# A change to a kernel

A Trainium2 kernel in raw Bass. Each change is traced through the code before it is run; then its result is given, and at the end why.

## The inputs

The reference program's inputs, by name, type and shape:

~~~text
x: float32 [64, 256, 256]
ctx_1024: float32 [64, 77, 256]
mask_BxSxS2_ik0: int32 [64, 256, 77]
g_xattn: float32 [1]
g_ffn: float32 [1]
L0_xattn_W: float32 [256, 256]
L0_xattn_b: float32 [256]
L0_ffn_weight: float32 [256, 256]
~~~

## The kernel

This version passes the check below.

~~~python
from contextlib import ExitStack
import concourse.bass as bass
from concourse import mybir
F32 = mybir.dt.float32
F32R = mybir.dt.float32r
I32 = mybir.dt.int32
ALU = mybir.AluOpType
ACT = mybir.ActivationFunctionType
AX = mybir.AxisListType
P = 128
R = 4
EPS = 1e-5
NEG = -1e9
DMA = 16
def flamingo_block(nc: bass.Bass, x: bass.AP, ctx: bass.AP, mask: bass.AP, g_xattn: bass.AP,
                   g_ffn: bass.AP, w_q: bass.AP, b_q: bass.AP, w_ffn: bass.AP, out: bass.AP):
    NB, S, D = x.shape
    K = ctx.shape[1]
    T = S // P
    C = D // P
    assert T == 2 and C == 2 and K <= P and NB % R == 0 and R * K <= 512 and T * D <= 512
    x_rows = x.rearrange("b (p j) d -> b p j d", j=T)
    out_rows = out.rearrange("b (p j) d -> b p j d", j=T)
    mask_rows = mask.rearrange("b (p j) k -> b p j k", j=T)
    ctx_keys = ctx.rearrange("b k d -> k b d")
    with ExitStack() as stack:
        def sb(name, shape, dt=F32):
            return stack.enter_context(nc.sbuf_tensor(name, shape, dt))
        def ps(name, shape):
            return stack.enter_context(nc.psum_tensor(name, shape, F32))
        def sem(name):
            return stack.enter_context(nc.semaphore(name))
        ident = sb("ident", [P, P])
        wq_raw = sb("wq_raw", [P, C, D])
        wq_c = sb("wq_c", [P, C, D])
        wf_raw = sb("wf_raw", [P, C, D])
        wf_pos = sb("wf_pos", [P, C, D])
        wf_sign = sb("wf_sign", [P, C, D])
        wf_c = sb("wf_c", [P, C, D])
        wf_t = sb("wf_t", [P, C, D], F32R)
        row_sum = sb("row_sum", [P, 2 * C])
        row_mean = sb("row_mean", [P, 2 * C])
        bq_col = sb("bq_col", [P, C])
        g_raw = sb("g_raw", [P, 2])
        g_tanh = sb("g_tanh", [P, 2])
        gate_attn = sb("gate_attn", [P, T])
        gate_ffn = sb("gate_ffn", [P, T])
        minus_half = sb("minus_half", [P, T])
        eps = sb("eps", [P, T])
        x_in = sb("x_in", [P, R, T, D])
        mask_in = sb("mask_in", [P, R, T, K], I32)
        ctx_v = sb("ctx_v", [K, R, D])
        ctx_q = sb("ctx_q", [K, R, D])
        ctx_t = sb("ctx_t", [P, C, R, K])
        m_sb = sb("m_sb", [P, C, R, K])
        nb_ctx = sb("nb_ctx", [K, R])
        xs = sb("xs", [P, 2, T, D])
        x_t = sb("x_t", [P, 2, C, S])
        l_t = sb("l_t", [K, 2, S])
        neg_mask = sb("neg_mask", [P, 2, T, K])
        neg_l = sb("neg_l", [P, 2, T, K])
        neg_max = sb("neg_max", [P, R, T])
        prob = sb("prob", [P, 2, T, K])
        prob_sum = sb("prob_sum", [P, R, T])
        recip = sb("recip", [P, R, T])
        c1 = sb("c1", [P, R, T])
        p_t = sb("p_t", [K, 2, S])
        x1 = sb("x1", [P, R, T, D])
        x1_hi = sb("x1_hi", [P, 2, C, S], F32R)
        x1_lo = sb("x1_lo", [P, 2, C, S], F32R)
        st1 = sb("st1", [P, 2, T, 6])
        mv1 = sb("mv1", [P, R, T, 2])
        ve1 = sb("ve1", [P, R, T])
        rstd1 = sb("rstd1", [P, R, T])
        st2 = sb("st2", [P, 2, T, 6])
        mv2 = sb("mv2", [P, R, T, 2])
        ve2 = sb("ve2", [P, R, T])
        rstd2 = sb("rstd2", [P, R, T])
        c2 = sb("c2", [P, R, T])
        y = sb("y", [P, R, T, D])
        xt_ps = ps("xt_ps", [P, C, S])
        ctx_ps = ps("ctx_ps", [P, 512])
        lt_ps = ps("lt_ps", [P, 512])
        row_ps = ps("row_ps", [P, 512])
        pt_ps = ps("pt_ps", [P, 512])
        pv_ps = ps("pv_ps", [P, T, D])
        x1t_ps = ps("x1t_ps", [P, C, S])
        ffn_ps = ps("ffn_ps", [P, T, D])
        const_loaded = sem("const_loaded")
        ident_ready = sem("ident_ready")
        half_ready = sem("half_ready")
        gate_ready = sem("gate_ready")
        tanh_ready = sem("tanh_ready")
        prep_step = sem("prep_step")
        wq_ready = sem("wq_ready")
        wf_ready = sem("wf_ready")
        wft_psum = sem("wft_psum")
        wft_ready = sem("wft_ready")
        x_loaded = [sem(f"x_loaded{r}") for r in range(R)]
        mask_loaded = [sem(f"mask_loaded{r}") for r in range(R)]
        ctxv_loaded = [sem(f"ctxv_loaded{r}") for r in range(R)]
        ctxq_loaded = sem("ctxq_loaded")
        y_stored = [sem(f"y_stored{r}") for r in range(R)]
        stats1_part = sem("stats1_part")
        stats1_done = sem("stats1_done")
        ve1_done = sem("ve1_done")
        rstd1_done = sem("rstd1_done")
        xs_done = sem("xs_done")
        negmask_done = sem("negmask_done")
        xt_psum = sem("xt_psum")
        xt_done = sem("xt_done")
        lt_psum = sem("lt_psum")
        lt_done = sem("lt_done")
        row_psum = sem("row_psum")
        logits_done = sem("logits_done")
        exp_done = sem("exp_done")
        pt_psum = sem("pt_psum")
        pt_done = sem("pt_done")
        recip_done = sem("recip_done")
        c1_done = sem("c1_done")
        pv_psum = sem("pv_psum")
        x1_done = sem("x1_done")
        stats2_part = sem("stats2_part")
        stats2_done = sem("stats2_done")
        ve2_done = sem("ve2_done")
        rstd2_done = sem("rstd2_done")
        c2_done = sem("c2_done")
        x1t_psum = sem("x1t_psum")
        hi_done = sem("hi_done")
        lo_done = sem("lo_done")
        ffn_psum = sem("ffn_psum")
        y_done = sem("y_done")
        ctx_psum = sem("ctx_psum")
        ctx_done = sem("ctx_done")
        def at_least(eng, s, value):
            if not isinstance(value, int) or value > 0:
                eng.wait_ge(s, value)
        def landed(t0, n):
            return t0 * (DMA // R) + DMA * (n // R + 1)
        def exists(t0, n):
            return not isinstance(t0, int) or 0 <= t0 + n < NB
        FIRST = R
        LAST = NB - R
        END = NB + 3
        def pipeline(eng, slot):
            for t in range(FIRST):
                slot(t - t % R, t % R)
            with eng.Fori(FIRST // R, LAST // R) as group:
                for r in range(R):
                    slot(group * R, r)
            for t in range(LAST, END):
                slot(t - t % R, t % R)
        block = stack.enter_context(nc.Block())
        @block.sync
        def _(sp):
            def load(t0, n):
                i = n % R
                sp.dma_start(x_in[:, i], x_rows[t0 + n]).then_inc(x_loaded[i], DMA)
                sp.dma_start(mask_in[:, i], mask_rows[t0 + n]).then_inc(mask_loaded[i], DMA)
                sp.dma_start(ctx_v[:, i], ctx_keys[:, t0 + n]).then_inc(ctxv_loaded[i], DMA)
            sp.dma_start(ctx_q[:], ctx_keys[:, 0:R]).then_inc(ctxq_loaded, DMA)
            sp.dma_start(wq_raw[:], w_q.rearrange("(c p) i -> p c i", c=C)).then_inc(const_loaded, DMA)
            sp.dma_start(x_in[:, 0], x_rows[0]).then_inc(x_loaded[0], DMA)
            sp.dma_start(bq_col[:], b_q.rearrange("(c p) -> p c", c=C),
                         allow_slow_non_contiguous=True).then_inc(const_loaded, DMA)
            sp.dma_start(g_raw[:, 0:1], g_xattn.partition_broadcast(P)).then_inc(const_loaded, DMA)
            sp.dma_start(g_raw[:, 1:2], g_ffn.partition_broadcast(P)).then_inc(const_loaded, DMA)
            sp.dma_start(wf_raw[:], w_ffn.rearrange("(c p) i -> p c i", c=C)).then_inc(const_loaded, DMA)
            sp.dma_start(mask_in[:, 0], mask_rows[0]).then_inc(mask_loaded[0], DMA)
            sp.dma_start(ctx_v[:, 0], ctx_keys[:, 0]).then_inc(ctxv_loaded[0], DMA)
            for n in range(1, R - 1):
                load(0, n)
            def slot(t0, r):
                t = t0 + r
                if r == 0 and exists(t0, R):
                    sp.wait_ge(ctx_psum, t + 2)
                    sp.dma_start(ctx_q[:], ctx_keys[:, bass.ds(t0 + R, R)]).then_inc(ctxq_loaded, DMA)
                if exists(t0, r - 3):
                    i = (r - 3) % R
                    at_least(sp, y_done, t - 2)
                    sp.dma_start(out_rows[t - 3], y[:, i]).then_inc(y_stored[i], DMA)
                if exists(t0, r + 3):
                    at_least(sp, x1_done, t)
                    at_least(sp, pv_psum, t)
                    at_least(sp, negmask_done, t)
                    load(t0, r + 3)
            pipeline(sp, slot)
            for i in range(R):
                sp.wait_ge(y_stored[i], DMA * (NB // R))
        @block.gpsimd
        def _(pool):
            pool.memset(ident[:], 0.0).then_inc(ident_ready, 1)
            pool.memset(minus_half[:], -0.5).then_inc(half_ready, 1)
            pool.memset(eps[:], EPS).then_inc(half_ready, 1)
            pool.wait_ge(ident_ready, 1)
            pool.affine_select(out=ident[:], in_=ident[:], compare_op=ALU.not_equal, fill=1.0, base=0,
                               pattern=[[-1, P]], channel_multiplier=1).then_inc(ident_ready, 1)
            pool.wait_ge(half_ready, 2)
            def add_eps(mv, ve, i, k, stats, ve_done):
                pool.wait_ge(stats, k)
                pool.tensor_tensor(ve[:, i], mv[:, i, :, 1], eps[:], ALU.add).then_inc(ve_done, 1)
            def power(ve, res, i, k, ve_done, res_done):
                pool.wait_ge(ve_done, k)
                pool.tensor_tensor(res[:, i], ve[:, i], minus_half[:], ALU.pow).then_inc(res_done, 1)
            def negmask(n):
                pool.tensor_scalar(neg_mask[:, n % 2], mask_in[:, n % R], -1.0, NEG, ALU.add,
                                   ALU.mult).then_inc(negmask_done, 1)
            add_eps(mv1, ve1, 0, 1, stats1_done, ve1_done)
            power(ve1, rstd1, 0, 1, ve1_done, rstd1_done)
            add_eps(mv1, ve1, 1, 2, stats1_done, ve1_done)
            power(ve1, rstd1, 1, 2, ve1_done, rstd1_done)
            pool.wait_ge(mask_loaded[0], DMA)
            negmask(0)
            pool.wait_ge(gate_ready, 2)
            def slot(t0, r):
                t = t0 + r
                if exists(t0, r + 1):
                    at_least(pool, logits_done, t)
                    pool.wait_ge(mask_loaded[(r + 1) % R], landed(t0, r + 1))
                if exists(t0, r + 1) and exists(t0, r - 1):
                    add_eps(mv1, ve1, (r + 1) % R, t + 2, stats1_done, ve1_done)
                if exists(t0, r + 1):
                    negmask(r + 1)
                if exists(t0, r + 1) and exists(t0, r - 1):
                    power(ve1, rstd1, (r + 1) % R, t + 2, ve1_done, rstd1_done)
                if exists(t0, r - 2):
                    i = (r - 2) % R
                    add_eps(mv2, ve2, i, t - 1, stats2_done, ve2_done)
                    power(ve2, rstd2, i, t - 1, ve2_done, rstd2_done)
                    pool.wait_ge(rstd2_done, t - 1)
                    pool.tensor_tensor(c2[:, i], rstd2[:, i], gate_ffn[:], ALU.mult).then_inc(c2_done, 1)
            pipeline(pool, slot)
        @block.scalar
        def _(act):
            def scale_rows(t0, n):
                i = n % R
                act.wait_ge(rstd1_done, t0 + n + 1)
                act.wait_ge(x_loaded[i], landed(t0, n))
                at_least(act, xt_psum, t0 + n - 1)
                for j in range(T):
                    ins = act.activation(xs[:, n % 2, j], x_in[:, i, j], ACT.Copy,
                                         scale=rstd1[:, i, j:j + 1])
                ins.then_inc(xs_done, 1)
            def keys_step(half, count):
                act.wait_ge(ctx_psum, count)
                act.activation(ctx_t[:, :, 2 * half:2 * half + 2, :],
                               ctx_ps[:, 0:C * 2 * K].rearrange("p (c b k) -> p c b k", c=C, b=2),
                               ACT.Copy).then_inc(ctx_done, 1)
            def m_step(c, count):
                act.wait_ge(ctx_psum, count)
                if c == 0:
                    act.activation(nb_ctx[:], ctx_ps[0:K, R * K:R * K + R], ACT.Copy, scale=-1.0)
                act.activation(m_sb[:, c], ctx_ps[:, 0:R * K].rearrange("p (b k) -> p b k", b=R),
                               ACT.Copy).then_inc(ctx_done, 1)
            act.wait_ge(const_loaded, 5 * DMA)
            act.activation(g_tanh[:], g_raw[:], ACT.Tanh).then_inc(tanh_ready, 1)
            keys_step(0, 1)
            keys_step(1, 2)
            m_step(0, 3)
            scale_rows(0, 0)
            act.wait_ge(wft_psum, 1)
            act.activation(wf_t[:], ffn_ps[:], ACT.Copy).then_inc(wft_ready, 1)
            def slot(t0, r):
                t = t0 + r
                if exists(t0, r):
                    act.wait_ge(xt_psum, t + 1)
                    at_least(act, lt_psum, t - 1)
                    act.activation(x_t[:, r % 2], xt_ps[:], ACT.Copy).then_inc(xt_done, 1)
                if r == 0 and exists(t0, r):
                    m_step(1, t + 4)
                if r in (1, 2) and exists(t0, R):
                    keys_step(r - 1, t + 4)
                if exists(t0, r - 1):
                    act.wait_ge(pt_psum, t)
                    at_least(act, pv_psum, t - 2)
                    act.activation(p_t[:, (r - 1) % 2], pt_ps[0:K, 0:S], ACT.Copy).then_inc(pt_done, 1)
                if exists(t0, r - 2):
                    act.wait_ge(x1t_psum, t - 1)
                    at_least(act, ffn_psum, t - 3)
                    act.activation(x1_hi[:, r % 2], x1t_ps[:], ACT.Copy).then_inc(hi_done, 1)
                if exists(t0, r):
                    act.wait_ge(lt_psum, t + 1)
                    at_least(act, row_psum, t - 1)
                    act.activation(l_t[:, r % 2], lt_ps[0:K, 0:S], ACT.Identity, scale=-1.0,
                                   bias=nb_ctx[:, r:r + 1]).then_inc(lt_done, 1)
                if exists(t0, r + 1):
                    scale_rows(t0, r + 1)
                if r == 3 and exists(t0, R):
                    m_step(0, t + 4)
                if exists(t0, r):
                    act.wait_ge(logits_done, t + 1)
                    at_least(act, pt_psum, t - 1)
                    for j in range(T):
                        ins = act.activation(prob[:, r % 2, j], neg_l[:, r % 2, j], ACT.Exp, scale=-1.0,
                                             bias=neg_max[:, r, j:j + 1],
                                             accum_out=prob_sum[:, r, j:j + 1])
                    ins.then_inc(exp_done, 1)
            pipeline(act, slot)
        @block.vector
        def _(dve):
            def moments(src, st, i, n, part):
                for j in range(T):
                    ins = dve.bn_stats(st[:, n % 2, j], src[:, i, j])
                ins.then_inc(part, 1)
            def combine(st, mv, i, n, done):
                for j in range(T):
                    ins = dve.bn_aggr(mv[:, i, j], st[:, n % 2, j])
                ins.then_inc(done, 1)
            def stats1(n):
                dve.wait_ge(x_loaded[n], DMA)
                moments(x_in, st1, n, n, stats1_part)
                dve.wait_ge(stats1_part, n + 1)
                combine(st1, mv1, n, n, stats1_done)
            step = [0]
            def prepared(ins):
                step[0] += 1
                ins.then_inc(prep_step, 1)
                return step[0]
            dve.wait_ge(const_loaded, 5 * DMA)
            dve.wait_ge(prep_step, prepared(dve.tensor_reduce(row_sum[:, 0:C], wq_raw[:], AX.X, ALU.add)))
            dve.wait_ge(prep_step, prepared(dve.tensor_scalar(row_mean[:, 0:C], row_sum[:, 0:C], 1.0 / D,
                                                              None, ALU.mult)))
            for c in range(C):
                ins = dve.tensor_scalar(wq_c[:, c], wq_raw[:, c], row_mean[:, c:c + 1], None, ALU.subtract)
            ins.then_inc(wq_ready, 1)
            stats1(0)
            stats1(1)
            dve.wait_ge(prep_step, prepared(dve.tensor_scalar(wf_pos[:], wf_raw[:], 0.0, None, ALU.is_gt)))
            dve.wait_ge(prep_step, prepared(dve.tensor_scalar(wf_sign[:], wf_raw[:], 0.0, None, ALU.is_lt)))
            dve.wait_ge(prep_step, prepared(dve.tensor_tensor(wf_sign[:], wf_pos[:], wf_sign[:],
                                                              ALU.subtract)))
            dve.wait_ge(prep_step, prepared(dve.tensor_reduce(row_sum[:, C:2 * C], wf_sign[:], AX.X, ALU.add)))
            dve.wait_ge(prep_step, prepared(dve.tensor_scalar(row_mean[:, C:2 * C], row_sum[:, C:2 * C],
                                                              1.0 / D, None, ALU.mult)))
            for c in range(C):
                ins = dve.tensor_scalar(wf_c[:, c], wf_sign[:, c], row_mean[:, C + c:C + c + 1], None,
                                        ALU.subtract)
            ins.then_inc(wf_ready, 1)
            dve.wait_ge(tanh_ready, 1)
            for j in range(T):
                dve.tensor_copy(gate_attn[:, j:j + 1], g_tanh[:, 0:1])
                ins = dve.tensor_copy(gate_ffn[:, j:j + 1], g_tanh[:, 1:2])
                ins.then_inc(gate_ready, 1)
            def slot(t0, r):
                t = t0 + r
                if exists(t0, r + 1) and exists(t0, r - 1):
                    dve.wait_ge(stats1_part, t + 2)
                if exists(t0, r - 3):
                    i = (r - 3) % R
                    dve.wait_ge(ffn_psum, t - 2)
                    dve.wait_ge(c2_done, t - 2)
                    if exists(t0, r - 7):
                        dve.wait_ge(y_stored[i], landed(t0, r - 7))
                    for j in range(T):
                        ins = dve.scalar_tensor_tensor(out=y[:, i, j], in0=ffn_ps[:, j],
                                                       scalar=c2[:, i, j:j + 1], in1=x1[:, i, j],
                                                       op0=ALU.mult, op1=ALU.add)
                    ins.then_inc(y_done, 1)
                if exists(t0, r + 1) and exists(t0, r - 1):
                    combine(st1, mv1, (r + 1) % R, r + 1, stats1_done)
                if exists(t0, r - 2):
                    dve.wait_ge(x1_done, t - 1)
                    moments(x1, st2, (r - 2) % R, r, stats2_part)
                if exists(t0, r - 1):
                    i = (r - 1) % R
                    dve.wait_ge(exp_done, t)
                    dve.reciprocal(recip[:, i], prob_sum[:, i]).then_inc(recip_done, 1)
                if exists(t0, r - 2):
                    dve.wait_ge(stats2_part, t - 1)
                    dve.wait_ge(hi_done, t - 1)
                    dve.tensor_tensor(x1_lo[:, r % 2], x1t_ps[:], x1_hi[:, r % 2].bitcast(F32),
                                      ALU.subtract).then_inc(lo_done, 1)
                    combine(st2, mv2, (r - 2) % R, r, stats2_done)
                if exists(t0, r):
                    dve.wait_ge(row_psum, t + 1)
                    dve.wait_ge(negmask_done, t + 1)
                    at_least(dve, exp_done, t - 1)
                if exists(t0, r - 1):
                    i = (r - 1) % R
                    dve.wait_ge(recip_done, t)
                    dve.tensor_tensor(c1[:, i], recip[:, i], gate_attn[:], ALU.mult).then_inc(c1_done, 1)
                if exists(t0, r):
                    for j in range(T):
                        ins = dve.tensor_tensor_reduce(out=neg_l[:, r % 2, j],
                                                       in0=row_ps[:, j * K:(j + 1) * K],
                                                       in1=neg_mask[:, r % 2, j], scale=1.0, scalar=3.0e38,
                                                       op0=ALU.add, op1=ALU.min,
                                                       accum_out=neg_max[:, r, j:j + 1])
                    ins.then_inc(logits_done, 1)
                if exists(t0, r - 1):
                    i = (r - 1) % R
                    dve.wait_ge(pv_psum, t)
                    dve.wait_ge(c1_done, t)
                    for j in range(T):
                        ins = dve.scalar_tensor_tensor(out=x1[:, i, j], in0=pv_ps[:, j],
                                                       scalar=c1[:, i, j:j + 1], in1=x_in[:, i, j],
                                                       op0=ALU.mult, op1=ALU.add)
                    ins.then_inc(x1_done, 1)
                if exists(t0, r + 2):
                    dve.wait_ge(x_loaded[(r + 2) % R], landed(t0, r + 2))
                    moments(x_in, st1, (r + 2) % R, r, stats1_part)
            pipeline(dve, slot)
        @block.tensor
        def _(pe):
            def keys_step(half, count):
                at_least(pe, ctx_done, count - 1)
                for c in range(C):
                    for b in range(2):
                        at = (c * 2 + b) * K
                        ins = pe.transpose(ctx_ps[:, at:at + K],
                                           ctx_q[:, 2 * half + b, c * P:(c + 1) * P], ident[0:K, 0:K])
                ins.then_inc(ctx_psum, 1)
            def m_step(c, count):
                pe.wait_ge(ctx_done, count - 1)
                if c == 0:
                    for b in range(R):
                        for o in range(C):
                            pe.matmul(ctx_ps[0:K, R * K + b:R * K + b + 1], ctx_t[:, o, b],
                                      bq_col[:, o:o + 1], start=(o == 0), stop=(o == C - 1))
                for o in range(C):
                    ins = pe.matmul(ctx_ps[:, 0:R * K], wq_c[:, o, c * P:(c + 1) * P],
                                    ctx_t[:, o].rearrange("p b k -> p (b k)"),
                                    start=(o == 0), stop=(o == C - 1))
                ins.then_inc(ctx_psum, 1)
            pe.wait_ge(ident_ready, 2)
            pe.wait_ge(ctxq_loaded, DMA)
            keys_step(0, 1)
            keys_step(1, 2)
            pe.wait_ge(const_loaded, 5 * DMA)
            pe.wait_ge(wq_ready, 1)
            m_step(0, 3)
            pe.wait_ge(wf_ready, 1)
            for i in range(C):
                for o in range(C):
                    ins = pe.transpose(ffn_ps[:, i, o * P:(o + 1) * P], wf_c[:, o, i * P:(i + 1) * P],
                                       ident[:])
            ins.then_inc(wft_psum, 1)
            pe.wait_ge(wft_ready, 1)
            def slot(t0, r):
                t = t0 + r
                if exists(t0, r):
                    pe.wait_ge(xs_done, t + 1)
                    at_least(pe, xt_done, t)
                    for c in range(C):
                        for j in range(T):
                            ins = pe.transpose(xt_ps[:, c, j * P:(j + 1) * P],
                                               xs[:, r % 2, j, c * P:(c + 1) * P], ident[:])
                    ins.then_inc(xt_psum, 1)
                if r == 0 and exists(t0, r):
                    m_step(1, t + 4)
                if r in (1, 2) and exists(t0, R):
                    pe.wait_ge(ctxq_loaded, landed(t0, R))
                    keys_step(r - 1, t + 4)
                if exists(t0, r - 1):
                    pe.wait_ge(exp_done, t)
                    at_least(pe, pt_done, t - 1)
                    for j in range(T):
                        ins = pe.transpose(pt_ps[0:K, j * P:(j + 1) * P], prob[:, (r - 1) % 2, j], ident[:])
                    ins.then_inc(pt_psum, 1)
                if exists(t0, r - 2):
                    pe.wait_ge(x1_done, t - 1)
                    at_least(pe, lo_done, t - 2)
                    for c in range(C):
                        for j in range(T):
                            ins = pe.transpose(x1t_ps[:, c, j * P:(j + 1) * P],
                                               x1[:, (r - 2) % R, j, c * P:(c + 1) * P], ident[:])
                    ins.then_inc(x1t_psum, 1)
                if exists(t0, r):
                    pe.wait_ge(xt_done, t + 1)
                    if r == 0:
                        pe.wait_ge(ctx_done, t + 4)
                    at_least(pe, lt_done, t)
                    for c in range(C):
                        ins = pe.matmul(lt_ps[0:K, 0:S], m_sb[:, c, r], x_t[:, r % 2, c],
                                        start=(c == 0), stop=(c == C - 1))
                    ins.then_inc(lt_psum, 1)
                if exists(t0, r - 1):
                    i = (r - 1) % R
                    pe.wait_ge(pt_done, t)
                    pe.wait_ge(ctxv_loaded[i], landed(t0, r - 1))
                    at_least(pe, x1_done, t - 1)
                    for j in range(T):
                        ins = pe.matmul(pv_ps[:, j], p_t[:, (r - 1) % 2, j * P:(j + 1) * P], ctx_v[:, i],
                                        start=True, stop=True)
                    ins.then_inc(pv_psum, 1)
                if exists(t0, r):
                    pe.wait_ge(lt_done, t + 1)
                    at_least(pe, logits_done, t)
                    for j in range(T):
                        ins = pe.transpose(row_ps[:, j * K:(j + 1) * K], l_t[:, r % 2, j * P:(j + 1) * P],
                                           ident[0:K, 0:K])
                    ins.then_inc(row_psum, 1)
                if r == 3 and exists(t0, R):
                    m_step(0, t + 4)
                if exists(t0, r - 2):
                    pe.wait_ge(lo_done, t - 1)
                    at_least(pe, y_done, t - 2)
                    for j in range(T):
                        for n, part in enumerate((x1_hi, x1_lo)):
                            for c in range(C):
                                ins = pe.matmul(ffn_ps[:, j], part[:, r % 2, c, j * P:(j + 1) * P],
                                                wf_t[:, c], start=(n == 0 and c == 0),
                                                stop=(n == 1 and c == C - 1))
                    ins.then_inc(ffn_psum, 1)
            pipeline(pe, slot)
_INS = ["x", "ctx_1024", "mask_BxSxS2_ik0", "g_xattn", "g_ffn", "L0_xattn_W", "L0_xattn_b", "L0_ffn_weight"]
def kernel(**inputs):
    import numpy as _np
    import concourse.bacc as _bacc
    from concourse import mybir as _mybir
    from concourse.bass_utils import run_bass_kernel_spmd as _run
    nc = _bacc.Bacc("TRN2", target_bir_lowering=False, num_devices=1)
    arrays, args = {}, []
    for name in _INS:
        a = _np.ascontiguousarray(inputs[name])
        arrays[f"in_{name}_dram"] = a
        args.append(nc.dram_tensor(f"in_{name}_dram", a.shape, _mybir.dt.from_np(a.dtype), kind="ExternalInput").ap())
    out = nc.dram_tensor("out_0_dram", inputs["x"].shape, _mybir.dt.float32, kind="ExternalOutput").ap()
    flamingo_block(nc, *args, out)
    r = _run(nc, [arrays], core_ids=[0])
    return r.results[0]["out_0_dram"]
~~~

## The check

Each version is built for the chip and then run in the instruction-level simulator with its race detector on. The run must end, and the outputs must be finite and agree with the reference within bounds. A version can fail by a data race, a semaphore race, a deadlock, NaN or inf, wrong values, a read of memory that it has not written, or a refusal by the build. The simulator fills memory that was never written with NaN and refuses most reads of bytes that still belong to an earlier tile.

## Change 1, to the kernel above

~~~diff
--- before.py
+++ after.py
@@ -47,13 +47,13 @@
         gate_ffn = sb("gate_ffn", [P, T])
         minus_half = sb("minus_half", [P, T])
         eps = sb("eps", [P, T])
+        one = sb("one", [P, T])
         x_in = sb("x_in", [P, R, T, D])
         mask_in = sb("mask_in", [P, R, T, K], I32)
         ctx_v = sb("ctx_v", [K, R, D])
         ctx_q = sb("ctx_q", [K, R, D])
-        ctx_t = sb("ctx_t", [P, C, R, K])
+        ctx_t = sb("ctx_t", [P, C, 2, K])
         m_sb = sb("m_sb", [P, C, R, K])
-        nb_ctx = sb("nb_ctx", [K, R])
         xs = sb("xs", [P, 2, T, D])
         x_t = sb("x_t", [P, 2, C, S])
         l_t = sb("l_t", [K, 2, S])
@@ -72,11 +72,14 @@
         mv1 = sb("mv1", [P, R, T, 2])
         ve1 = sb("ve1", [P, R, T])
         rstd1 = sb("rstd1", [P, R, T])
+        mr1 = sb("mr1", [P, R, T])
+        shift1 = sb("shift1", [P, R, T])
         st2 = sb("st2", [P, 2, T, 6])
         mv2 = sb("mv2", [P, R, T, 2])
         ve2 = sb("ve2", [P, R, T])
         rstd2 = sb("rstd2", [P, R, T])
         c2 = sb("c2", [P, R, T])
+        ffn_scaled = sb("ffn_scaled", [P, 2, D])
         y = sb("y", [P, R, T, D])
         xt_ps = ps("xt_ps", [P, C, S])
         ctx_ps = ps("ctx_ps", [P, 512])
@@ -99,12 +102,14 @@
         x_loaded = [sem(f"x_loaded{r}") for r in range(R)]
         mask_loaded = [sem(f"mask_loaded{r}") for r in range(R)]
         ctxv_loaded = [sem(f"ctxv_loaded{r}") for r in range(R)]
-        ctxq_loaded = sem("ctxq_loaded")
+        ctxq_loaded = [sem(f"ctxq_loaded{h}") for h in range(R // 2)]
         y_stored = [sem(f"y_stored{r}") for r in range(R)]
         stats1_part = sem("stats1_part")
         stats1_done = sem("stats1_done")
         ve1_done = sem("ve1_done")
         rstd1_done = sem("rstd1_done")
+        mr1_done = sem("mr1_done")
+        shift1_done = sem("shift1_done")
         xs_done = sem("xs_done")
         negmask_done = sem("negmask_done")
         xt_psum = sem("xt_psum")
@@ -129,7 +134,9 @@
         hi_done = sem("hi_done")
         lo_done = sem("lo_done")
         ffn_psum = sem("ffn_psum")
+        ffn_scaled_done = sem("ffn_scaled_done")
         y_done = sem("y_done")
+        y_last_done = sem("y_last_done")
         ctx_psum = sem("ctx_psum")
         ctx_done = sem("ctx_done")
         def at_least(eng, s, value):
@@ -158,7 +165,7 @@
                 sp.dma_start(x_in[:, i], x_rows[t0 + n]).then_inc(x_loaded[i], DMA)
                 sp.dma_start(mask_in[:, i], mask_rows[t0 + n]).then_inc(mask_loaded[i], DMA)
                 sp.dma_start(ctx_v[:, i], ctx_keys[:, t0 + n]).then_inc(ctxv_loaded[i], DMA)
-            sp.dma_start(ctx_q[:], ctx_keys[:, 0:R]).then_inc(ctxq_loaded, DMA)
+            sp.dma_start(ctx_q[:, 0:2], ctx_keys[:, 0:2]).then_inc(ctxq_loaded[0], DMA)
             sp.dma_start(wq_raw[:], w_q.rearrange("(c p) i -> p c i", c=C)).then_inc(const_loaded, DMA)
             sp.dma_start(x_in[:, 0], x_rows[0]).then_inc(x_loaded[0], DMA)
             sp.dma_start(bq_col[:], b_q.rearrange("(c p) -> p c", c=C),
@@ -168,16 +175,19 @@
             sp.dma_start(wf_raw[:], w_ffn.rearrange("(c p) i -> p c i", c=C)).then_inc(const_loaded, DMA)
             sp.dma_start(mask_in[:, 0], mask_rows[0]).then_inc(mask_loaded[0], DMA)
             sp.dma_start(ctx_v[:, 0], ctx_keys[:, 0]).then_inc(ctxv_loaded[0], DMA)
-            for n in range(1, R - 1):
-                load(0, n)
+            load(0, 1)
+            sp.dma_start(ctx_q[:, 2:4], ctx_keys[:, 2:4]).then_inc(ctxq_loaded[1], DMA)
+            load(0, 2)
             def slot(t0, r):
                 t = t0 + r
-                if r == 0 and exists(t0, R):
-                    sp.wait_ge(ctx_psum, t + 2)
-                    sp.dma_start(ctx_q[:], ctx_keys[:, bass.ds(t0 + R, R)]).then_inc(ctxq_loaded, DMA)
+                if r % 2 == 0 and exists(t0, r + 4):
+                    sp.wait_ge(ctx_psum, 2 * t + 1)
+                    sp.dma_start(ctx_q[:, r:r + 2],
+                                 ctx_keys[:, bass.ds(t + 4, 2)]).then_inc(ctxq_loaded[r // 2], DMA)
                 if exists(t0, r - 3):
                     i = (r - 3) % R
                     at_least(sp, y_done, t - 2)
+                    at_least(sp, y_last_done, t - 2)
                     sp.dma_start(out_rows[t - 3], y[:, i]).then_inc(y_stored[i], DMA)
                 if exists(t0, r + 3):
                     at_least(sp, x1_done, t)
@@ -192,10 +202,11 @@
             pool.memset(ident[:], 0.0).then_inc(ident_ready, 1)
             pool.memset(minus_half[:], -0.5).then_inc(half_ready, 1)
             pool.memset(eps[:], EPS).then_inc(half_ready, 1)
+            pool.memset(one[:], 1.0).then_inc(half_ready, 1)
             pool.wait_ge(ident_ready, 1)
             pool.affine_select(out=ident[:], in_=ident[:], compare_op=ALU.not_equal, fill=1.0, base=0,
                                pattern=[[-1, P]], channel_multiplier=1).then_inc(ident_ready, 1)
-            pool.wait_ge(half_ready, 2)
+            pool.wait_ge(half_ready, 3)
             def add_eps(mv, ve, i, k, stats, ve_done):
                 pool.wait_ge(stats, k)
                 pool.tensor_tensor(ve[:, i], mv[:, i, :, 1], eps[:], ALU.add).then_inc(ve_done, 1)
@@ -205,27 +216,40 @@
             def negmask(n):
                 pool.tensor_scalar(neg_mask[:, n % 2], mask_in[:, n % R], -1.0, NEG, ALU.add,
                                    ALU.mult).then_inc(negmask_done, 1)
-            add_eps(mv1, ve1, 0, 1, stats1_done, ve1_done)
-            power(ve1, rstd1, 0, 1, ve1_done, rstd1_done)
-            add_eps(mv1, ve1, 1, 2, stats1_done, ve1_done)
-            power(ve1, rstd1, 1, 2, ve1_done, rstd1_done)
+            def shift(i, k):
+                pool.wait_ge(rstd1_done, k)
+                pool.tensor_tensor(mr1[:, i], mv1[:, i, :, 0], rstd1[:, i], ALU.mult).then_inc(mr1_done, 1)
+                pool.wait_ge(mr1_done, k)
+                pool.tensor_tensor(shift1[:, i], one[:], mr1[:, i], ALU.subtract).then_inc(shift1_done, 1)
+            for n in range(2):
+                add_eps(mv1, ve1, n, n + 1, stats1_done, ve1_done)
+                power(ve1, rstd1, n, n + 1, ve1_done, rstd1_done)
+                shift(n, n + 1)
             pool.wait_ge(mask_loaded[0], DMA)
             negmask(0)
             pool.wait_ge(gate_ready, 2)
             def slot(t0, r):
                 t = t0 + r
-                if exists(t0, r + 1):
-                    at_least(pool, logits_done, t)
-                    pool.wait_ge(mask_loaded[(r + 1) % R], landed(t0, r + 1))
                 if exists(t0, r + 1) and exists(t0, r - 1):
                     add_eps(mv1, ve1, (r + 1) % R, t + 2, stats1_done, ve1_done)
+                    power(ve1, rstd1, (r + 1) % R, t + 2, ve1_done, rstd1_done)
+                    shift((r + 1) % R, t + 2)
+                if exists(t0, r - 3):
+                    i = (r - 3) % R
+                    pool.wait_ge(ffn_scaled_done, t - 2)
+                    if exists(t0, r - 7):
+                        pool.wait_ge(y_stored[i], landed(t0, r - 7))
+                    pool.tensor_tensor(y[:, i, T - 1], ffn_scaled[:, (r - 3) % 2], x1[:, i, T - 1],
+                                       ALU.add).then_inc(y_last_done, 1)
+                if exists(t0, r + 1):
+                    pool.wait_ge(mask_loaded[(r + 1) % R], landed(t0, r + 1))
+                    at_least(pool, logits_done, t)
+                if exists(t0, r - 2):
+                    add_eps(mv2, ve2, (r - 2) % R, t - 1, stats2_done, ve2_done)
                 if exists(t0, r + 1):
                     negmask(r + 1)
-                if exists(t0, r + 1) and exists(t0, r - 1):
-                    power(ve1, rstd1, (r + 1) % R, t + 2, ve1_done, rstd1_done)
                 if exists(t0, r - 2):
                     i = (r - 2) % R
-                    add_eps(mv2, ve2, i, t - 1, stats2_done, ve2_done)
                     power(ve2, rstd2, i, t - 1, ve2_done, rstd2_done)
                     pool.wait_ge(rstd2_done, t - 1)
                     pool.tensor_tensor(c2[:, i], rstd2[:, i], gate_ffn[:], ALU.mult).then_inc(c2_done, 1)
@@ -234,29 +258,27 @@
         def _(act):
             def scale_rows(t0, n):
                 i = n % R
-                act.wait_ge(rstd1_done, t0 + n + 1)
+                act.wait_ge(shift1_done, t0 + n + 1)
                 act.wait_ge(x_loaded[i], landed(t0, n))
                 at_least(act, xt_psum, t0 + n - 1)
                 for j in range(T):
-                    ins = act.activation(xs[:, n % 2, j], x_in[:, i, j], ACT.Copy,
-                                         scale=rstd1[:, i, j:j + 1])
+                    ins = act.activation(xs[:, n % 2, j], x_in[:, i, j], ACT.Identity,
+                                         scale=rstd1[:, i, j:j + 1], bias=shift1[:, i, j:j + 1])
                 ins.then_inc(xs_done, 1)
-            def keys_step(half, count):
+            def keys_step(count):
                 act.wait_ge(ctx_psum, count)
-                act.activation(ctx_t[:, :, 2 * half:2 * half + 2, :],
-                               ctx_ps[:, 0:C * 2 * K].rearrange("p (c b k) -> p c b k", c=C, b=2),
+                act.activation(ctx_t[:], ctx_ps[:, 0:C * 2 * K].rearrange("p (c b k) -> p c b k", c=C, b=2),
                                ACT.Copy).then_inc(ctx_done, 1)
-            def m_step(c, count):
+            def m_step(c, pair, count):
                 act.wait_ge(ctx_psum, count)
-                if c == 0:
-                    act.activation(nb_ctx[:], ctx_ps[0:K, R * K:R * K + R], ACT.Copy, scale=-1.0)
-                act.activation(m_sb[:, c], ctx_ps[:, 0:R * K].rearrange("p (b k) -> p b k", b=R),
-                               ACT.Copy).then_inc(ctx_done, 1)
+                act.activation(m_sb[:, c, 2 * pair:2 * pair + 2],
+                               ctx_ps[:, 0:2 * K].rearrange("p (b k) -> p b k", b=2),
+                               ACT.Copy).then_inc(ctx_done, c + 1)
             act.wait_ge(const_loaded, 5 * DMA)
             act.activation(g_tanh[:], g_raw[:], ACT.Tanh).then_inc(tanh_ready, 1)
-            keys_step(0, 1)
-            keys_step(1, 2)
-            m_step(0, 3)
+            keys_step(1)
+            m_step(0, 0, 2)
+            m_step(1, 0, 4)
             scale_rows(0, 0)
             act.wait_ge(wft_psum, 1)
             act.activation(wf_t[:], ffn_ps[:], ACT.Copy).then_inc(wft_ready, 1)
@@ -266,10 +288,10 @@
                     act.wait_ge(xt_psum, t + 1)
                     at_least(act, lt_psum, t - 1)
                     act.activation(x_t[:, r % 2], xt_ps[:], ACT.Copy).then_inc(xt_done, 1)
-                if r == 0 and exists(t0, r):
-                    m_step(1, t + 4)
-                if r in (1, 2) and exists(t0, R):
-                    keys_step(r - 1, t + 4)
+                if r % 2 == 0 and exists(t0, r + 2):
+                    keys_step(2 * t + 5)
+                if r % 2 == 1 and exists(t0, r + 1):
+                    m_step(1, (r // 2 + 1) % 2, 2 * t + 6)
                 if exists(t0, r - 1):
                     act.wait_ge(pt_psum, t)
                     at_least(act, pv_psum, t - 2)
@@ -278,15 +300,21 @@
                     act.wait_ge(x1t_psum, t - 1)
                     at_least(act, ffn_psum, t - 3)
                     act.activation(x1_hi[:, r % 2], x1t_ps[:], ACT.Copy).then_inc(hi_done, 1)
+                if exists(t0, r - 3):
+                    act.wait_ge(c2_done, t - 2)
+                    act.wait_ge(ffn_psum, t - 2)
+                    at_least(act, y_last_done, t - 4)
+                    act.activation(ffn_scaled[:, (r - 3) % 2], ffn_ps[:, T - 1], ACT.Copy,
+                                   scale=c2[:, (r - 3) % R, T - 1:T]).then_inc(ffn_scaled_done, 1)
                 if exists(t0, r):
                     act.wait_ge(lt_psum, t + 1)
                     at_least(act, row_psum, t - 1)
-                    act.activation(l_t[:, r % 2], lt_ps[0:K, 0:S], ACT.Identity, scale=-1.0,
-                                   bias=nb_ctx[:, r:r + 1]).then_inc(lt_done, 1)
+                    act.activation(l_t[:, r % 2], lt_ps[0:K, 0:S], ACT.Copy,
+                                   scale=-1.0).then_inc(lt_done, 1)
                 if exists(t0, r + 1):
                     scale_rows(t0, r + 1)
-                if r == 3 and exists(t0, R):
-                    m_step(0, t + 4)
+                if r % 2 == 0 and exists(t0, r + 2):
+                    m_step(0, (r // 2 + 1) % 2, 2 * t + 6)
                 if exists(t0, r):
                     act.wait_ge(logits_done, t + 1)
                     at_least(act, pt_psum, t - 1)
@@ -318,6 +346,8 @@
                 return step[0]
             dve.wait_ge(const_loaded, 5 * DMA)
             dve.wait_ge(prep_step, prepared(dve.tensor_reduce(row_sum[:, 0:C], wq_raw[:], AX.X, ALU.add)))
+            dve.wait_ge(prep_step, prepared(dve.tensor_tensor(row_sum[:, 0:C], row_sum[:, 0:C], bq_col[:],
+                                                              ALU.subtract)))
             dve.wait_ge(prep_step, prepared(dve.tensor_scalar(row_mean[:, 0:C], row_sum[:, 0:C], 1.0 / D,
                                                               None, ALU.mult)))
             for c in range(C):
@@ -345,26 +375,25 @@
                 t = t0 + r
                 if exists(t0, r + 1) and exists(t0, r - 1):
                     dve.wait_ge(stats1_part, t + 2)
+                if exists(t0, r - 1):
+                    dve.wait_ge(exp_done, t)
+                    dve.reciprocal(recip[:, (r - 1) % R], prob_sum[:, (r - 1) % R]).then_inc(recip_done, 1)
+                if exists(t0, r + 1) and exists(t0, r - 1):
+                    combine(st1, mv1, (r + 1) % R, r + 1, stats1_done)
                 if exists(t0, r - 3):
                     i = (r - 3) % R
                     dve.wait_ge(ffn_psum, t - 2)
                     dve.wait_ge(c2_done, t - 2)
                     if exists(t0, r - 7):
                         dve.wait_ge(y_stored[i], landed(t0, r - 7))
-                    for j in range(T):
+                    for j in range(T - 1):
                         ins = dve.scalar_tensor_tensor(out=y[:, i, j], in0=ffn_ps[:, j],
                                                        scalar=c2[:, i, j:j + 1], in1=x1[:, i, j],
                                                        op0=ALU.mult, op1=ALU.add)
                     ins.then_inc(y_done, 1)
-                if exists(t0, r + 1) and exists(t0, r - 1):
-                    combine(st1, mv1, (r + 1) % R, r + 1, stats1_done)
                 if exists(t0, r - 2):
                     dve.wait_ge(x1_done, t - 1)
                     moments(x1, st2, (r - 2) % R, r, stats2_part)
-                if exists(t0, r - 1):
-                    i = (r - 1) % R
-                    dve.wait_ge(exp_done, t)
-                    dve.reciprocal(recip[:, i], prob_sum[:, i]).then_inc(recip_done, 1)
                 if exists(t0, r - 2):
                     dve.wait_ge(stats2_part, t - 1)
                     dve.wait_ge(hi_done, t - 1)
@@ -391,6 +420,7 @@
                     i = (r - 1) % R
                     dve.wait_ge(pv_psum, t)
                     dve.wait_ge(c1_done, t)
+                    at_least(dve, y_last_done, t - 4)
                     for j in range(T):
                         ins = dve.scalar_tensor_tensor(out=x1[:, i, j], in0=pv_ps[:, j],
                                                        scalar=c1[:, i, j:j + 1], in1=x_in[:, i, j],
@@ -402,33 +432,28 @@
             pipeline(dve, slot)
         @block.tensor
         def _(pe):
-            def keys_step(half, count):
+            def keys_step(pair, count):
                 at_least(pe, ctx_done, count - 1)
                 for c in range(C):
                     for b in range(2):
                         at = (c * 2 + b) * K
                         ins = pe.transpose(ctx_ps[:, at:at + K],
-                                           ctx_q[:, 2 * half + b, c * P:(c + 1) * P], ident[0:K, 0:K])
+                                           ctx_q[:, 2 * pair + b, c * P:(c + 1) * P], ident[0:K, 0:K])
                 ins.then_inc(ctx_psum, 1)
             def m_step(c, count):
-                pe.wait_ge(ctx_done, count - 1)
-                if c == 0:
-                    for b in range(R):
-                        for o in range(C):
-                            pe.matmul(ctx_ps[0:K, R * K + b:R * K + b + 1], ctx_t[:, o, b],
-                                      bq_col[:, o:o + 1], start=(o == 0), stop=(o == C - 1))
+                pe.wait_ge(ctx_done, count)
                 for o in range(C):
-                    ins = pe.matmul(ctx_ps[:, 0:R * K], wq_c[:, o, c * P:(c + 1) * P],
+                    ins = pe.matmul(ctx_ps[:, 0:2 * K], wq_c[:, o, c * P:(c + 1) * P],
                                     ctx_t[:, o].rearrange("p b k -> p (b k)"),
                                     start=(o == 0), stop=(o == C - 1))
-                ins.then_inc(ctx_psum, 1)
+                ins.then_inc(ctx_psum, c + 1)
             pe.wait_ge(ident_ready, 2)
-            pe.wait_ge(ctxq_loaded, DMA)
+            pe.wait_ge(ctxq_loaded[0], DMA)
             keys_step(0, 1)
-            keys_step(1, 2)
             pe.wait_ge(const_loaded, 5 * DMA)
             pe.wait_ge(wq_ready, 1)
-            m_step(0, 3)
+            m_step(0, 1)
+            m_step(1, 2)
             pe.wait_ge(wf_ready, 1)
             for i in range(C):
                 for o in range(C):
@@ -446,11 +471,11 @@
                             ins = pe.transpose(xt_ps[:, c, j * P:(j + 1) * P],
                                                xs[:, r % 2, j, c * P:(c + 1) * P], ident[:])
                     ins.then_inc(xt_psum, 1)
-                if r == 0 and exists(t0, r):
-                    m_step(1, t + 4)
-                if r in (1, 2) and exists(t0, R):
-                    pe.wait_ge(ctxq_loaded, landed(t0, R))
-                    keys_step(r - 1, t + 4)
+                if r % 2 == 0 and exists(t0, r + 2):
+                    pe.wait_ge(ctxq_loaded[(r // 2 + 1) % 2], landed(t0, r + 2))
+                    keys_step((r // 2 + 1) % 2, 2 * t + 5)
+                if r % 2 == 1 and exists(t0, r + 1):
+                    m_step(1, 2 * t + 4)
                 if exists(t0, r - 1):
                     pe.wait_ge(exp_done, t)
                     at_least(pe, pt_done, t - 1)
@@ -467,8 +492,8 @@
                     ins.then_inc(x1t_psum, 1)
                 if exists(t0, r):
                     pe.wait_ge(xt_done, t + 1)
-                    if r == 0:
-                        pe.wait_ge(ctx_done, t + 4)
+                    if r % 2 == 0:
+                        pe.wait_ge(ctx_done, 2 * t + 4)
                     at_least(pe, lt_done, t)
                     for c in range(C):
                         ins = pe.matmul(lt_ps[0:K, 0:S], m_sb[:, c, r], x_t[:, r % 2, c],
@@ -490,11 +515,12 @@
                         ins = pe.transpose(row_ps[:, j * K:(j + 1) * K], l_t[:, r % 2, j * P:(j + 1) * P],
                                            ident[0:K, 0:K])
                     ins.then_inc(row_psum, 1)
-                if r == 3 and exists(t0, R):
-                    m_step(0, t + 4)
+                if r % 2 == 0 and exists(t0, r + 2):
+                    m_step(0, 2 * t + 5)
                 if exists(t0, r - 2):
                     pe.wait_ge(lo_done, t - 1)
                     at_least(pe, y_done, t - 2)
+                    at_least(pe, ffn_scaled_done, t - 2)
                     for j in range(T):
                         for n, part in enumerate((x1_hi, x1_lo)):
                             for c in range(C):
~~~

### Trace

**Step 1. Hunks.**
- Buffers: new `one`, `mr1`, `shift1`, `ffn_scaled[P,2,D]`; `ctx_t` holds one pair; `nb_ctx` removed.
- Semaphores: `ctxq_loaded` split in two; new `mr1_done`, `shift1_done`, `ffn_scaled_done`, `y_last_done`.
- SP: `ctx_q` loaded by pairs; the store also waits on `y_last_done`.
- Pool: `one`, `shift`, the last block of `y` from `ffn_scaled`, slot reordered.
- ACT: `xs` with bias `shift1`; `ctx_done` steps 1, 1, 2; new read of `ffn_ps[:, T - 1]`; `l_t` without bias.
- DVE: `bq_col` subtracted from `row_sum`; reciprocal and `combine(st1)` moved up; `y` for j=0 only; wait on `y_last_done`.
- PE: bias matmuls removed; `ctx_psum` steps 1, 1, 2; FFN waits on `ffn_scaled_done`.

**Step 2. Arithmetic.** Does the folded bias give the old logits? Now `xs` = rstd·x + 1 − mean·rstd = xhat + 1. `wq_c[o,i]` = W[o,i] − (rowsum_o − b_o)/D. Sum over i of (xhat_i + 1)·wq_c[o,i] has three parts. Since Σxhat = 0, the xhat part is Σ xhat_i·W[o,i]. The constant part is rowsum_o − (rowsum_o − b_o) = b_o. The result is W·xhat + b, the old value, so dropping `nb_ctx` is consistent. `bq_col` is "(c p) -> p c", the same row layout as `wq_raw`, and it is covered by `const_loaded >= 5 * DMA`.

**Step 3. `ctx_psum` and `ctx_done` counts.** PE prologue: keys gives 1, `m_step(0, 1)` waits `ctx_done` 1 and gives 2, `m_step(1, 2)` waits 2 and gives 4. ACT waits 1, 2, 4 and brings `ctx_done` to 1, 2, 4.
- t=0: PE keys waits `ctx_done` 4, gives 5; ACT `keys_step(5)` gives 5. PE `m_step(0, 5)` gives 6; ACT waits 6, gives 6.
- t=1: PE `m_step(1, 6)` gives 8; ACT waits 2+6 = 8, gives 8.
- t=2: keys count 9 waits 8. Each pair of slots adds 4, matching 2t+5 at even t.
- The last keys step is t = NB−4, its `m_step(1)` is t = NB−3, total 2NB. At t = NB−2 the logits wait 2t+4 = 2NB is met.

The waited values are 1 mod 4 (keys, SP), 2 mod 4 and 0 mod 4; the jump by 2 skips only 3 mod 4, which no line waits on.

**Step 4. `m_sb`, `ctx_t`, `ctx_q`.** Can ACT overwrite `m_sb` under a reader? At t=0, pair 1 (entries 2, 3) is written and read at t=2, 3. At t=2, ACT writes pair 0 after `ctx_psum >= 10`, raised by a matmul issued after the logits matmuls of t=0 and 1. The Trainium skill, "PSUM — Partial Sum Buffer", states that matmuls start and complete in program order, so those readers are finished. At odd t the logits matmul inherits the even slot's wait 2t+4.

`ctx_t` is rewritten after `ctx_psum >= 2t+5`, later than the previous `m_step(1)`.

SP at t=0 rewrites `ctx_q[:, 0:2]` after `ctx_psum >= 1`, the prologue transposes. At t=2 it waits 5, the keys step of t=0 that read entries 2:4. PE waits: t=0, `ctxq_loaded[1] >= landed(0,2)` = 16; t=2, `ctxq_loaded[0] >= landed(0,4)` = 32; t=4, `landed(4,2)` = 32. Each equals the number of loads issued, with one DMA in flight per semaphore.

**Step 5. `shift1`.** Pool writes `mr1` after `rstd1_done >= k` and `shift1` after `mr1_done >= k`; `one` is covered by `half_ready >= 3`. ACT reads entry (t+1)%4 after `shift1_done >= t+2`. Counts: the prologue gives 2, slot 0 skips, slot 1 gives 3, which ACT slot 1 needs. Reuse four samples later passes through `stats1_done`, which DVE raises after `exp_done >= t`, itself after the old `scale_rows` on ACT.

**Step 6. `y`, `ffn_scaled`, `x1`.** Pool slot t reads `ffn_scaled` after `ffn_scaled_done >= t−2`. ACT rewrites the same half two slots later after `y_last_done >= t−4`: at t=5 the wait is 1, Pool's add for sample 0. DVE overwrites `x1[:, i]` for sample t−1 after `y_last_done >= t−4`, Pool's read for sample t−5. Pool's write of `y[:, i, 1]` waits `y_stored`; SP waits for both halves. All Pool operands are in SBUF.

**Step 7. Cycles from the reordering.** DVE slot t begins with `exp_done >= t`, raised in ACT slot t−1, which needs only DVE slot t−1's `logits_done`. ACT slot t needs `c2_done >= t−2` (Pool slot t−1) and `ffn_psum >= t−2` (end of PE slot t−1). Pool slot t needs `stats1_done >= t+2`, early in DVE slot t. ACT's `scale_rows` needs `shift1_done`, the first block of Pool slot t, before Pool waits on ACT. PE's `ffn_scaled_done >= t−2` comes from mid ACT slot t, whose earlier waits are on early PE work. Every wait points backward, so all are met.

**Step 8. The bank of `ffn_ps`.** `ffn_ps` is [P, 2, 256] fp32 when D = C·P = 256: 512 × 4 B = 2048 B, exactly one bank. Eight PSUM tensors of 2 KiB fill the eight banks, so j=0 and j=1 share a bank on all 128 partitions.

Two readers now exist for sample t−3:
- DVE: `dve.wait_ge(ffn_psum, t - 2)`, `dve.wait_ge(c2_done, t - 2)`, then `in0=ffn_ps[:, j]` for j=0.
- ACT: `act.wait_ge(c2_done, t - 2)`, `act.wait_ge(ffn_psum, t - 2)`, then reads `ffn_ps[:, T - 1]`.

Is either ordered after the other? Take t=3. Before its read DVE waits `stats1_part >= 5`, `exp_done >= 3`, `ffn_psum >= 1`, `c2_done >= 1`. `exp_done` 3 comes from ACT slot 2, before ACT's read in slot 3. DVE never waits on `ffn_scaled_done`.

Before its read ACT slot 3 waits:
- `xt_psum >= 4`, `ctx_psum >= 12`, `pt_psum >= 3`, `pv_psum >= 1`, `x1t_psum >= 2`.
- The PE work behind these waits `xs_done` 4, `exp_done` 3, `x1_done >= 2` and `lo_done >= 1`, all from slot 2 of ACT or DVE. The end of PE slot 2 has `y_done >= 0`, skipped.
- `c2_done` 1 comes from Pool slot 2, which depends on DVE slot 2.

Nothing reaches `y_done >= 1`. At a middle t the same holds: PE slot t−1 waits only `y_done >= t−3`, the previous sample. The same skill page states that any two engines on one bank and quadrant collide, ScalarE read against VectorE read included, also at disjoint columns. The two reads are unordered in every slot from 3 to NB+2.

**Step 9. Other PSUM and legality.** `x1t_ps` keeps `hi_done` between its ACT and DVE readers. The new FFN write waits on both `y_done` and `ffn_scaled_done`. The new ACT read has fp32 operands and a [P,1] `scale` pointer, as the skill allows. SBUF growth is a few KiB.

**Step 10. Weighing.** Values, counts and liveness hold. The one fault is step 8: ACT and DVE read the single bank of `ffn_ps` with no semaphore between them, first at t=3, and the missing order is structural on every schedule. The forecast is a PSUM bank conflict reported as a data race; the remaining doubt is only whether the detector counts a read against a read.

Verdict before the run: it fails with a data race (chance of passing: 14 in 100).

### Result

The version failed with a data race.

~~~text
PsumBankConflict: PSUM bank conflict (core 0): Activation READ(ffn_ps) and the earlier DVE READ(ffn_ps) both use PSUM bank 7, partitions 0-31, and nothing orders them: the earlier instruction is DVE instruction #63 and engine Activation is only synchronized with DVE instructions through #57.
Prior Instruction I-1011 : DVE TensorScalarPtr wait:S[c2_done]>=1 out=[dt.float32@y_set:[[2048, 128], [1, 256]]] in=[dt.float32@ffn_ps_set:[[512, 128], [1, 256]], dt.float32@c2_set:[[8, 128], [1, 1]], dt.float32@x1_set:[[2048, 128], [1, 256]]] op0=AluOpType.mult reverse0=False op1=AluOpType.add reverse1=False apply_transpose=False is_tensor_scalar_addr=False is_scalar_tensor_tensor=True is_tensor_tensor_scan=False negate_second_output=False  update:S[y_done]++1
Current Instruction I-612 : ACT Activation wait:S[ffn_psum]>=1 out=[dt.float32@ffn_scaled_set:[[512, 128], [1, 256]]] in=[dt.float32@ffn_ps_set+256:[[512, 128], [1, 256]], 0, dt.float32@c2_set+1:[[8, 128], [1, 1]], 0] func=ActivationFunctionType.Copy  update:S[ffn_scaled_done]++1
~~~

## Trying a fix

Step 8 found it. I-1011 is the DVE read of `ffn_ps` that raises `y_done`; I-612 is ACT's read at +256 that raises `ffn_scaled_done`. Both waits show count 1, hence t=3. ACT knows DVE through #57, not #63; it must wait for `y_done`.

~~~diff
--- before.py
+++ after.py
@@ -304,4 +304,5 @@
                     act.wait_ge(c2_done, t - 2)
                     act.wait_ge(ffn_psum, t - 2)
+                    act.wait_ge(y_done, t - 2)
                     at_least(act, y_last_done, t - 4)
                     act.activation(ffn_scaled[:, (r - 3) % 2], ffn_ps[:, T - 1], ACT.Copy,
~~~

`y_done >= t - 2` puts ACT's read after DVE's of the same sample; PE already waits for both before rewriting the bank. No cycle: DVE reaches that update in slot t on `exp_done >= t`, `ffn_psum` and `c2_done` from slot t-1, and an older store. At t=3 the count is 1, and both conditions are `exists(t0, r - 3)`. The remaining risk is a fault elsewhere in the large change, hidden by this early stop. Chance of passing: 88 in 100.

The patched version passed the check.

The pass confirms that ordering ACT's read after `y_done` removes the reported conflict without a deadlock or a second fault in the simulator; the patched version was not run on a chip. The patch cures the fault. It gives up the overlap of the two reads of `ffn_ps`, which the shared bank forbids, and keeps the split of `y`. The opposite order, DVE waiting on `ffn_scaled_done`, is another place to mend, not run.

## Why change 1 failed

The deciding rule is in the Trainium skill, "PSUM — Partial Sum Buffer": two engines on one bank and quadrant collide, read against read and at disjoint columns included. In the original kernel DVE read both `j` blocks in one loop. ACT's only read of `ffn_ps`, for `wf_t`, preceded `pe.wait_ge(wft_ready, 1)` and so every FFN matmul.

By that page a chip would raise `PSUM_COLLISION` and mostly return wrong data when the two reads overlap in time (not run).

The trace in hindsight. The forecast was right, by the right cause, and step 8 decided it.

On recount, the counts of step 8 hold. Some loose statements do not touch the verdict. Step 4 has pair 1 of `m_sb` written at t=0; ACT writes its c=0 half in slot 0 and its c=1 half in slot 1, both before the logits of t=2. Step 7 also says that `exp_done` needs only `logits_done`, but ACT's exponential in slot t−1 waits for `pt_psum >= t - 2` as well, which PE raised in slot t−2. Step 9's growth of a few KiB is at most about 2 KiB per partition, nearly all of it `ffn_scaled`, while `ctx_t` shrinks. Step 7 says that DVE slot t begins with `exp_done >= t`, but `stats1_part >= t + 2`, raised by DVE's own slot t−1, comes first. Step 8's list of ACT's waits leaves out `lt_psum >= 2`, which PE raised in slot 1.

The result settles the doubt of step 10: the detector counts a read against a read. The patched version differs from the failing one only by one added wait, and its pass supports steps 2 to 7 in the simulator.

To carry over. When evacuation of a PSUM tensor is split between ScalarE and VectorE, compute whether the parts share a 2 KiB bank and quadrant. If they do, one read must be ordered after the completion of the other, for example by a wait on its semaphore or through a chain of waits; a common wait on the matmul does not order them.
